# A change to a kernel

A Trainium2 kernel in raw Bass. Each change is traced through the code before it is run; then its result is given, and at the end why.

## The kernel

This version passes the check below. Parts that the changes do not touch are left out, as marked.

~~~python
from contextlib import ExitStack
import concourse.bass as bass
from concourse import mybir
from concourse.alu_op_type import AluOpType as ALU
ACT = mybir.ActivationFunctionType
AX = mybir.AxisListType
F32 = mybir.dt.float32
I32 = mybir.dt.int32
BF16 = mybir.dt.bfloat16
P = 128
C = 64
J = 4
F = J * C
TG = 8
GE = TG * P
SLOTS = 4
BANKS = 4
CH = 2
STRIP = P // BANKS
NEAR = 24
REACH = 88
# ... lines 22 to 30 left out
    def __init__(self, nodes, edges):
        self.nodes = nodes
        self.edges = edges
        self.tiles = -(-(nodes + REACH) // (2 * P))
        self.half = self.tiles * P
        self.chunks = -(-self.tiles // CH)
        self.rows = 2 * self.half
        self.groups = SLOTS * (-(-edges // (GE * SLOTS)))
        self.edge_tiles = self.groups * TG
        self.padded_edges = self.groups * GE
        self.full_tiles = -(-edges // P)
        self.dump = self.rows
        self.sum_rows = self.rows + P
        self.rounds = self.groups // SLOTS
        self.early = self.tiles - LATE
        self.hand_tiles = self.rounds // TURN
        self.node_from = self.rounds - self.early
# ... lines 48 to 52 left out
    def __init__(self, misfit, misfit_made, patterns, copied, up_out, sz):
        self.misfit, self.misfit_made = misfit, misfit_made
        self.patterns, self.copied, self.up_out = patterns, copied, up_out
        self.tiles, self.chunks = sz.tiles, sz.chunks
        self.counts = {}
# ... lines 58 to 71 left out
def at_least(engine, semaphore, value):
    if isinstance(value, int) and value <= 0:
        return
    engine.wait_ge(semaphore, value)
# ... lines 76 to 108 left out
    last = count // 2 - 2
# ... lines 110 to 117 left out
def slot_of(i, u, ahead=0):
    return i + (u + ahead) // SLOTS, (u + ahead) % SLOTS
def build(nc, x_cm, edges_in, hand_in, dst_pt, dst_rows, first_dst, rbf_in, w_up_dram, table_dram, out, sz):
    G = sz.groups
    with ExitStack() as top:
        def sem(name):
            return top.enter_context(nc.semaphore(name))
        def keep(name, shape, dt=F32):
            return top.enter_context(nc.sbuf_tensor(name, shape, dt))
# ... lines 127 to 129 left out
        fold_halves = keep("fold_halves", [P, P])
        x = keep("x", [P, sz.tiles, J, P])
        sums = keep("sums", [P, 2, sz.rows])
        table = keep("table", [P, WEIGHT_COLUMNS])
        at = 0
        parts = {}
# ... lines 136 to 139 left out
        eps_col = keep("eps_col", [P, 1])
# ... lines 141 to 144 left out
        base_i = keep("base_i", [P, G], I32)
# ... lines 146 to 157 left out
        with ExitStack() as ctx:
            def sb(name, shape, dt=F32):
                return ctx.enter_context(nc.sbuf_tensor(name, shape, dt))
# ... lines 161 to 175 left out
            up_ps = [[ctx.enter_context(nc.psum_tensor(f"up_ps{s}_{q}", [P, J, 2, C], F32))
# ... lines 177 to 233 left out
            def _(dve):
# ... lines 235 to 295 left out
                for h in range(2):
                    dots = w_m4[:, h * F + 2 * C:h * F + 3 * C]
                    nc.vector.tensor_scalar(dots, dots, float(3.0 ** -0.5), None, ALU.mult).then_inc(dve_step, 1)
                dve.wait_ge(dve_step, 12 + 2 * (BANKS - 1))
# ... lines 300 to 302 left out
            def _(pe):
                pe.wait_ge(w_up_in, 16)
                def project(k):
# ... lines 306 to 309 left out
                    for q, t in enumerate(chunks[k]):
                        for j in range(J):
                            last = nc.tensor.matmul(up_ps[s][q][:, j, :, :], x[:, t, j, :],
                                                    w_up[:, min(j, 1), :], start=True, stop=True)
                        last.then_inc(up_done, 1)
                for k in range(len(chunks)):
                    project(k)
# ... lines 317 to 332 stand in the diff
    def tiles_of(g, b):
        return min(2, max(0, full(g) - first_tile(b)))
    w_m1, w_m2, w_m3, w_m4 = parts["w_m1"], parts["w_m2"], parts["w_m3"], parts["w_m4"]
    with ExitStack() as ctx:
        def sb(name, shape, dt=F32):
            return ctx.enter_context(nc.sbuf_tensor("near_" + name, shape, dt))
        def ps(name, shape):
            return ctx.enter_context(nc.psum_tensor("near_" + name, shape, F32))
        def sem(name):
            return ctx.enter_context(nc.semaphore("near_" + name))
        X = [sb(f"X{s}", [P, TG + (s == SLOTS - 1), F]) for s in range(SLOTS)]
        hand_idx = sb("hand_idx", [1, P], I32)
        hid = sb("hid", [P, 4 * P])
        node.b.append(hid[:, :].rearrange("p (j n) -> p j n", j=J))
        hid3 = [sb(f"hid3_{s}", [P, 4 * P]) for s in range(2)]
        prod = [sb(f"prod{s}", [P, TG, 8, C]) for s in range(2)]
        hot = [sb(f"hot{s}", [P, TG, 4, NEAR]) for s in range(2)]
        strips = [sb(f"strips{s}", [P, F]) for s in range(2)]
        shift = [sb(f"shift{s}", [P, REACH]) for s in range(2)]
# ... lines 352 to 360 stand in the diff
        mark_ps = ps("mark_ps", [P, 512])
        lanes = mark_ps[:, 0:REACH]
        marks = mark_ps[:, P:P + TG * NEAR].rearrange("p (t w) -> p t w", t=TG)
        acc = mark_ps[:, 3 * P:4 * P]
        gathered = [sem(f"gathered{s}") for s in range(SLOTS)]
        mm1, mm2, mm3, mm4 = sem("mm1"), sem("mm2"), sem("mm3"), sem("mm4")
# ... lines 367 to 370 left out
        summed, strips_out = sem("summed"), sem("strips_out")
# ... lines 372 to 426 left out
        def _(pe):
# ... lines 428 to 435 left out
            def in_cells(weights, done):
                clear(pe, cells_cleared)
                for q in range(2):
                    for h in range(2):
                        rows = slice(h * C, (h + 1) * C)
                        nc.tensor.matmul(hid_ps[q * C:(q + 1) * C, h, :], weights[rows, rows],
                                         hid[rows, q * 2 * P:(q + 1) * 2 * P], start=True, stop=True).then_inc(done, 1)
# ... lines 443 to 448 left out
            def layer4(g, u, r):
                if r == 0:
                    pe.wait_ge(act3, g + 1)
                for k in range(2):
# ... lines 453 to 464 stand in the diff
                    pe.wait_ge(hot_done, g + 1)
                    pe.wait_ge(prod_done, BANKS * g + sum(tiles_of(g, b) > 0 for b in range(BANKS)))
                    at_least(pe, strips_out, g)
                    at_least(pe, added, g)
                for c in range(4):
                    for b in range(BANKS):
                        if k >= tiles_of(g, b) and (k > 0 or c > 0):
                            continue
                        t = first_tile(b) + k
                        rows = slice(strip_of(b), strip_of(b) + NEAR)
                        if c == 0:
                            done = nc.tensor.matmul(strip_ps[rows, :, :], hot[u % 2][:, t, 0, :],
# ... lines 477 to 481 left out
                if k == 1:
                    done.then_inc(summed, 1)
            def to_nodes(g, u):
# ... lines 485 to 489 left out
                done.then_inc(shifted, 1)
            def step(i, u, k, m, r):
                g = SLOTS * i + u
                static = isinstance(g, int)
                ni, nu = slot_of(i, u, 1)
                ahead = not (static and g + 1 >= G)
                here = not (static and g >= G)
                if ahead:
                    if k is not None and u == 0:
                        at_least(pe, node.o_squared, k)
                    if k is not None and u == 1:
                        pe.wait_ge(node.sq_done, k + 1)
                    layer1(ni, nu)
                if not (static and g < 2):
# ... lines 504 to 530 stand in the diff
                layer2(0, 0)
# ... lines 532 to 540 stand in the diff
                g = SLOTS * i + u
                out = (hid, hid, hid3[u % 2])[layer]
                act.wait_ge((mm1, mm2, mm3)[layer], (2, 4, 4)[layer] * (g + 1))
                if layer == 2:
                    at_least(act, mm4, BANKS * (g - 1))
                nc.scalar.activation(out[:, :].rearrange("p (r n) -> p r n", r=2), hid_ps, ACT.Silu).then_inc((act1, act2, act3)[layer], 1)
            def copy_strips(g, u):
                act.wait_ge(summed, g + 1)
                at_least(act, shifted, g - 1)
                nc.scalar.activation(strips[u % 2][:, :], sum_ps[:, 0:F], ACT.Copy).then_inc(strips_out, 1)
            def step(i, u, k, m, r):
                g = SLOTS * i + u
                static = isinstance(g, int)
                ni, nu = slot_of(i, u, 1)
                if not (static and g + 1 >= G):
                    silu(0, ni, nu)
                    silu(1, ni, nu)
# ... lines 558 to 564 stand in the diff
                if static and g == G - 1:
                    node.take(act, sz.early, 1, late_ps[sz.early], 0)
            with path.fast(act):
                path.begin(act)
                silu(0, 0, 0)
# ... lines 570 to 578 stand in the diff
                dve.wait_ge(loaded[u], 16 * n_in * (i + 1))
                at_least(dve, hot_done, g)
                at_least(dve, summed, g - 1)
                nc.vector.tensor_tensor(marks, lanes[:, 0:NEAR].unsqueeze(1).to_broadcast([P, TG, NEAR]),
                                        rel[:, bass.ds(g * TG, TG)].unsqueeze(2).to_broadcast([P, TG, NEAR]),
                                        ALU.is_equal).then_inc(marked, 1)
                dve.wait_ge(marked, g + 1)
                nc.vector.tensor_tensor(hot[u % 2][:, :, :, :],
                                        marks.unsqueeze(2).to_broadcast([P, TG, 4, NEAR]),
                                        sh[u][:, :, :].unsqueeze(3).to_broadcast([P, TG, 4, NEAR]),
                                        ALU.mult).then_inc(hot_done, 1)
# ... lines 590 to 594 left out
            def products(g, i, u, m, r, b):
# ... lines 596 to 598 left out
                t = from_t = slice(first_tile(b), first_tile(b) + n)
                if b == 0:
                    turn = TG * TURN - (u == SLOTS - 1)
                    dve.wait_ge(gathered[u], 16 * (turn * m + TG * r + full(g) - in_hand(u, m, r)))
                    at_least(dve, summed, g - 1)
                if b == BANKS - 1 and in_hand(u, m, r):
# ... lines 605 to 611 stand in the diff
                for v in range(2):
                    done = nc.vector.tensor_tensor(prod[u % 2][:, t, 1 + 3 * v:4 + 3 * v, :],
                                                   tpw_ps[b][:, 0:n, 1 + v:2 + v, :].to_broadcast([P, n, 3, C]),
                                                   x1, ALU.mult)
                done.then_inc(prod_done, 1)
            def add_nodes(g):
                first = dve.value_load(base_i[0:1, bass.ds(g, 1)], min_val=0, max_val=sz.rows - REACH)
                here = sums[:, :, bass.ds(first, REACH)]
                dve.wait_ge(shifted, g + 1)
                at_least(dve, added, g)
                nc.vector.tensor_tensor(here, node_ps, here, ALU.add).then_inc(added, 1)
            def step(i, u, k, m, r):
                g = SLOTS * i + u
# ... lines 625 to 634 stand in the diff
                if here:
                    for b in range(BANKS):
# ... lines 637 to 659 stand in the diff
    reduce_lag = 2
    copy_lag = 2
    scatter_lag = 3
    w_m1, w_m2, w_m3, w_m4 = parts["w_m1"], parts["w_m2"], parts["w_m3"], parts["w_m4"]
    with ExitStack() as ctx:
        def sb(name, shape, dt=F32):
            return ctx.enter_context(nc.sbuf_tensor("any_" + name, shape, dt))
        def ps(name, shape):
            return ctx.enter_context(nc.psum_tensor("any_" + name, shape, F32))
        def sem(name):
            return ctx.enter_context(nc.semaphore("any_" + name))
        room = sums[:, :, :].rearrange("p b n -> p (b n)")
        each = TG * (C + F)
        X = [room[:, s * each:(s + 1) * each].rearrange("p (t f) -> p t f", t=TG) for s in range(SLOTS)]
        part = room[:, SLOTS * each:(SLOTS + 1) * each].rearrange("p (t k c) -> p t k c", t=TG, k=5)
        hid1 = sb("hid1", [P, 4 * P])
        hid2 = sb("hid2", [P, 4 * P])
        hid3 = [sb(f"hid3_{s}", [P, 4 * P]) for s in range(2)]
        scaled = [sb(f"scaled{s}", [P, TG, 2, C]) for s in range(2)]
# ... lines 679 to 686 left out
        before = sb("before", [P, TG, P], BF16)
# ... lines 688 to 696 left out
        hid_ps = [ps(f"hid_ps{b}", [P, 4 * P]) for b in range(2)]
        tpw_ps = [ps(f"tpw_ps{b}", [P, 2, J, C]) for b in range(4)]
# ... lines 699 to 705 left out
        mm4 = sem("mm4")
# ... lines 707 to 715 left out
        summed = sem("summed")
# ... lines 717 to 797 left out
            def layer4(g, u, q):
                if q == 0:
                    pe.wait_ge(act3, g + 1)
                at_least(pe, part_done, 4 * g - 4 + q + 1)
                nc.tensor.matmul(tpw_ps[q][:, :, :, :], hid3[u % 2][:, q * P:(q + 1) * P],
                                 w_m4[:, :], start=True, stop=True).then_inc(mm4, 1)
# ... lines 804 to 1019 left out
def collect(nc, block, path, sz, sums_dram, identity, sums, node):
    tiles = sz.rows // P
    with ExitStack() as ctx:
        def sem(name):
            return ctx.enter_context(nc.semaphore("collect_" + name))
        def ps(name, shape):
            return ctx.enter_context(nc.psum_tensor("collect_" + name, shape, F32))
        rows = [ctx.enter_context(nc.sbuf_tensor(f"collect_rows{s}", [P, F], F32)) for s in range(2)]
        turn_ps = [ps(f"turn_ps{s}", [P, 2, P]) for s in range(2)]
        tile_ps = ps("tile_ps", [P, 2, 2 * P])
        acc = ps("acc", [P, P])
# ... lines 1031 to 1033 left out
        def _(sp):
            def load(i, s):
                n = 2 * i + s
                at_least(sp, turned, n - 1)
                sp.dma_start(rows[s][:, :], sums_dram[bass.ds(n * P, P), :]).then_inc(rows_in[s], 16)
            with path.general(sp):
                in_pairs(sp, load, tiles)
                sp.wait_ge(node.o_squared, sz.tiles)
        @block.tensor
        def _(pe):
            def turn(i, s):
# ... lines 1045 to 1047 left out
                for b in range(2):
                    done = nc.tensor.transpose(turn_ps[s][:, b, :], rows[s][:, b * P:(b + 1) * P], identity[:, :])
                done.then_inc(turned, 1)
            with path.general(pe):
                in_pairs(pe, turn, tiles)
                pe.wait_ge(kept, tiles)
                for k in range(sz.tiles):
# ... lines 1055 to 1060 stand in the diff
                n = 2 * i + s
                act.wait_ge(turned, n + 1)
                nc.scalar.activation(sums[:, :, bass.ds(n * P, P)], turn_ps[s][:, :, :], ACT.Copy).then_inc(kept, 1)
            with path.general(act):
                in_pairs(act, keep, tiles)
                for k in range(sz.tiles):
                    node.take(act, k, 0, tile_ps, k)
                    node.give(act, k, 0, tile_ps)
# ... lines 1069 to 1081 stand in the diff
            return ctx.enter_context(nc.semaphore("node_" + name))
        self.nc, self.sums = nc, sums
        self.x = x
        self.w_lin = parts["w_lin"].rearrange("p (v c) -> p v c", v=3)
        self.w_self, self.w_back = (parts[name].rearrange("p (v c) -> p v c", v=2) for name in ("w_self", "w_back"))
        self.poly0, self.poly1 = parts["poly0"], parts["poly1"]
        self.a = [sb(f"a{s}", [P, J, P]) for s in range(2)]
# ... lines 1089 to 1100 stand in the diff
        nc = self.nc
        for j in range(J):
            for h in range(2):
                done = nc.tensor.matmul(bank[:, j // 2, j % 2 * P:(j % 2 + 1) * P], self.w_lin[:, (0, 1, 2, 1)[j], C - h * C:C - h * C + P],
                                        self.sums[:, j // 2, bass.ds(k * (2 * P) + h * P, P)],
                                        start=h == 0, stop=h == 1)
        done.then_inc(self.a_done, 1)
# ... lines 1108 to 1117 stand in the diff
    def contract(self, dve, k, s, acc, part):
        nc, step = self.nc, self.poly_step
        a0, a1, vv = self.a[s][:, 0, :], self.a[s][:, 1:4, :], self.vv[s][:, :]
        if part == 0:
            at_least(dve, self.b_done, 2 * k)
            dve.wait_ge(self.a_out, k + 1)
            nc.vector.tensor_scalar(acc, a0, self.poly1[:, 2:3], self.poly1[:, 1:2], ALU.mult,
                                    ALU.add).then_inc(step, 1)
        if part == 1:
            dve.wait_ge(step, 7 * k + 1)
            nc.vector.tensor_tensor(acc, acc, a0, ALU.mult).then_inc(step, 1)
            dve.wait_ge(self.sq_done, k + 1)
            nc.vector.tensor_reduce(vv, self.a_sq[s][:, :, :].rearrange("p j n -> p n j"), AX.X,
                                    ALU.add).then_inc(step, 1)
        if part == 2:
            dve.wait_ge(step, 7 * k + 3)
            nc.vector.scalar_tensor_tensor(out=acc, in0=vv, scalar=self.poly1[:, 3:4], in1=acc, op0=ALU.mult,
                                           op1=ALU.add).then_inc(step, 1)
        if part == 3:
            dve.wait_ge(step, 7 * k + 4)
            nc.vector.scalar_tensor_tensor(out=self.b[s][:, 1:4, :], in0=acc.unsqueeze(1).to_broadcast([P, 3, P]),
                                           scalar=self.poly1[:, 0:1], in1=a1, op0=ALU.add,
                                           op1=ALU.mult).then_inc(self.b_done, 1)
        if part == 4:
            dve.wait_ge(self.b_done, 2 * k + 1)
            nc.vector.tensor_scalar(acc, a0, self.poly0[:, 3:4], self.poly0[:, 1:2], ALU.mult,
                                    ALU.add).then_inc(step, 1)
        if part == 5:
            dve.wait_ge(step, 7 * k + 5)
            nc.vector.tensor_tensor(acc, acc, a0, ALU.mult).then_inc(step, 1)
        if part == 6:
            dve.wait_ge(step, 7 * k + 6)
            nc.vector.scalar_tensor_tensor(out=acc, in0=vv, scalar=self.poly0[:, 4:5], in1=acc, op0=ALU.mult,
                                           op1=ALU.add).then_inc(step, 1)
        if part == 7:
            dve.wait_ge(step, 7 * k + 7)
            nc.vector.scalar_tensor_tensor(out=acc, in0=acc, scalar=self.poly0[:, 0:1], in1=a0, op0=ALU.add,
                                           op1=ALU.mult).then_inc(self.acc_done, 1)
        if part == 8:
            dve.wait_ge(self.acc_done, k + 1)
            nc.vector.scalar_tensor_tensor(out=self.b[s][:, 0, :], in0=vv, scalar=self.poly0[:, 2:3], in1=acc,
                                           op0=ALU.mult, op1=ALU.add).then_inc(self.b_done, 1)
    def back(self, pe, k, s, bank):
        nc, here, b = self.nc, self.x[:, bass.ds(k, 1), :, :], self.b[s]
        pe.wait_ge(self.b_done, 2 * k + 2)
        for at, comps, v in ((bank[:, 0, 0:P], slice(0, 1), 0), (bank[:, 0, P:2 * P], slice(1, 2), 1),
                             (bank[:, 1, :], slice(2, 4), 1)):
# ... lines 1165 to 1186 stand in the diff
        def sb(name, shape, dt=F32):
            return ctx.enter_context(nc.sbuf_tensor("fin_" + name, shape, dt))
        def ps(name, shape):
# ... lines 1190 to 1204 stand in the diff
        sd = [sb(f"sd{s}", [P, Q, 2]) for s in range(2)]
        rs = [sb(f"rs{s}", [P, Q, 2]) for s in range(2)]
# ... lines 1207 to 1216 stand in the diff
        moments_cleared = sem("moments_cleared")
        y_done = sem("y_done")
        scaled = sem("scaled")
        y_out = [sem(f"y_out{s}") for s in range(2)]
        @block.sync
        def _(sp):
            for m, tiles in enumerate(batches):
# ... lines 1224 to 1226 left out
                             y[s][:, 0:len(tiles), :, :].rearrange("p q h f -> p (q h) f")).then_inc(y_out[s], 16)
            for s in range(2):
# ... lines 1229 to 1242 stand in the diff
                pe.wait_ge(z_done, 2 * (m + 1))
                for q, t in enumerate(tiles):
# ... lines 1245 to 1247 left out
                    for j in range(1, J):
                        last = nc.tensor.transpose(z_ps[s][q][:, j, :], z[s][:, q, j, :],
                                                   identity[:, :])
# ... lines 1251 to 1276 stand in the diff
                s, used = m % 2, len(tiles)
                act.wait_ge(mv_done, 2 * tiles.stop)
                nc.scalar.activation(sd[s][:, 0:used, :], mv[s][:, 0:used, :, 1], ACT.Sqrt,
                                     bias=eps_col[:, 0:1]).then_inc(sd_done, 1)
# ... lines 1281 to 1284 left out
                for q in range(used):
                    for h in range(2):
                        last = nc.scalar.activation(y[s][:, q, h, :].rearrange("p (j c) -> p j c", j=J),
                                                    z_ps[s][q][:, :, h * C:(h + 1) * C], ACT.Identity,
                                                    bias=nb[s][:, q, h:h + 1], scale=rs[s][:, q, h:h + 1])
                    last.then_inc(y_done, 1)
# ... lines 1291 to 1319 stand in the diff
                of = slice(tiles.start, tiles.stop)
                used = len(tiles)
                nc.vector.scalar_tensor_tensor(out=z[s][:, 0:used, 1, :], in0=o[:, 0, of, 1, :], scalar=gain[:, 3:4],
                                               in1=x[:, of, 1, :], op0=ALU.mult, op1=ALU.add).then_inc(z_done, 1)
                nc.vector.scalar_tensor_tensor(
# ... lines 1325 to 1327 left out
                    op1=ALU.add).then_inc(z_done, 1)
            def moments(m):
# ... lines 1330 to 1341 left out
            def scales(m):
# ... lines 1343 to 1348 left out
                nc.vector.scalar_tensor_tensor(out=nb[s][:, 0:used, :], in0=mv[s][:, 0:used, :, 0], scalar=-1.0,
                                               in1=rs[s][:, 0:used, :], op0=ALU.mult, op1=ALU.mult).then_inc(nb_done, 1)
# ... lines 1351 to 1358 left out
def lay_out_weights(w):
# ... lines 1360 to 1365 left out
    def scalar_vector(name):
        return np.concatenate([two_blocks(w[name + "0"]), two_blocks(w[name + "1"])], axis=1)
    def on_parity(name, parity):
        rows = np.zeros((2 * C, 3 * C), w[name].dtype)
        rows[parity * C:(parity + 1) * C, C:2 * C] = w[name]
# ... lines 1371 to 1377 stand in the diff
        "w_m2": two_blocks(w["M2"]), "w_m3": two_blocks(w["M3"]), "w_m4": two_blocks(m4),
        "poly0": np.tile(w["Wc0"], (2, 1)), "poly1": np.tile(w["Wc1"], (2, 1)), "affine": np.tile(affine, (2, 1)),
    }
    return scalar_vector("W_up"), np.concatenate([parts[name] for name, _width in WEIGHT_PARTS], axis=1)
def kernel(x, src, dst, edge_attr_16, edge_attr_4, **layer):
    import numpy as np
# ... lines 1384 to 1386 left out
    sz = Shapes(x.shape[0], src.shape[0])
# ... lines 1388 to 1418 left out
~~~

## The check

Each version is built for the chip and then run in the instruction-level simulator with its race detector on. The run must end, and the outputs must be finite and agree with the reference within bounds. A version can fail by a data race, a semaphore race, a deadlock, NaN or inf, wrong values, a read of memory that it has not written, or a refusal by the build. The simulator fills memory that was never written with NaN and refuses most reads of bytes that still belong to an earlier tile. The race detector takes semaphore waits and drains, with what follows from them, as order. Queue order serves between TensorE's matmuls and transposes, except in the row-tile case below; on another engine it does not order a compute instruction's write after an earlier compute instruction's read, whatever the distance. It also counts as data races, when nothing orders them, two engines on one PSUM bank and 32-partition quadrant, reads included; two matmuls from different row tiles of one tiling mode into one bank and quadrant; and two Pool instructions in which different Q7 cores both read or both write the same 16 partitions, the cores being counted from each operand's start partition. A wait on an engine's compute instruction covers its earlier compute instructions. Most reads of SBUF or PSUM bytes last written under another tensor's name are refused, padding included.

## Change 1, to the kernel above

~~~diff
--- before.py
+++ after.py
@@ -317,16 +317,16 @@
                 pe.wait_ge(far_made, 1)
                 nc.tensor.matmul(count_ps[:, :], ones[:, :], far[:, 0:1], start=True, stop=True).then_inc(counted, 1)
         path = Path(misfit, misfit_made, patterns, copied, up_out, sz)
-        node = NodeWork(nc, top, sz, x, sums, parts)
+        node = NodeWork(nc, top, sz, x, sums, parts, fold_halves)
         any_pool = edges_any(nc, block, path, sz, up_dram, sums_dram, dst_pt, dst_rows, load_edges, idx, sh, rbf,
                              loaded, parts, lane_col, base_i, sums)
         collect(nc, block, path, sz, sums_dram, identity, sums, node)
         edges_near(nc, block, path, sz, up_dram, hand_in, load_edges, idx, sh, rbf, loaded, parts, lane_row, rel, strip_at,
-                   base_i, sums, node)
+                   base_i, sums, eps_col, node)
         block.gpsimd(any_pool)
         finish(nc, block, sz, x, sums, out, identity, fold_halves, parts, eps_col, node)
 def edges_near(nc, block, path, sz, up_dram, hand_in, load_edges, idx, sh, rbf, loaded, parts, lane_row, rel, strip_at, base_i,
-               sums, node):
+               sums, eps_col, node):
     G = sz.groups
     def full(g):
         return min(TG, max(0, sz.full_tiles - g * TG)) if isinstance(g, int) else TG
@@ -352,9 +352,14 @@
         layers_ps = ps("layers_ps", [P, 2, 4 * P])
         hid_ps, tile_ps = layers_ps[:, :, 0:2 * P], layers_ps[:, :, 2 * P:4 * P]
         tpw_ps = [ps(f"tpw_ps{b}", [P, 2, J, C]) for b in range(BANKS)]
-        late_ps = {sz.early: hid_ps,
-                   sz.early + 1: tpw_ps[0][:, :, :, :].rearrange("p k j c -> p (k j c)").rearrange(
-                       "p (b n) -> p b n", b=2)}
+        product_banks = [bank[:, :, :, :].rearrange("p k j c -> p (k j c)") for bank in tpw_ps]
+        late_ps = {sz.early: product_banks[3].rearrange("p (b n) -> p b n", b=2),
+                   sz.early + 1: product_banks[0].rearrange("p (b n) -> p b n", b=2)}
+        assert tiles_of(G - 1, 3) == 0
+        for buffers, last in ((node.a, node.a[0]), (node.a_sq, node.a_sq[0]), (node.vv, node.vv[0]),
+                              (node.b, hid3[G % 2][:, :].rearrange("p (j n) -> p j n", j=J))):
+            buffers.append(last)
+        last_ps = product_banks[1][:, 0:P], product_banks[2][:, 0:3 * P].rearrange("p (j n) -> p j n", j=3)
         sum_ps = ps("sum_ps", [P, 512])
         strip_ps = sum_ps[:, 0:F].rearrange("p (j c) -> p j c", j=J)
         node_ps = sum_ps[:, F:F + 2 * REACH].rearrange("p (b n) -> p b n", b=2)
@@ -453,12 +458,14 @@
                     q = 2 * r + k
                     for h in range(2):
                         rows = slice(h * C, (h + 1) * C)
+                        if k >= tiles_of(g, 2 * r + h):
+                            continue
                         if k == 0:
                             at_least(pe, prod_done, BANKS * (g - 1) + 2 * r + h + 1)
                         done = nc.tensor.matmul(tpw_ps[2 * r + h][:, k, :, :],
                                                 hid3[u % 2][rows, q * P:(q + 1) * P],
                                                 w_m4[rows, h * F:(h + 1) * F], start=True, stop=True)
-                        if k == 1:
+                        if k == tiles_of(g, 2 * r + h) - 1:
                             done.then_inc(mm4, 1)
             def sum_strips(g, u, k):
                 if k == 0:
@@ -504,27 +511,30 @@
                     to_nodes(g - 2, u % 2)
                 if here:
                     layer4(g, u, 0)
+                    if not ahead:
+                        layer4(g, u, 1)
                 if ahead:
                     layer2(ni, nu)
                 if not (static and not 1 <= g <= G):
                     sum_strips(g - 1, (u - 1) % 2, 0)
                 if ahead:
                     layer3(ni, nu)
-                if here:
+                if here and ahead:
                     layer4(g, u, 1)
                 if k is not None and u in (0, SLOTS - 1) and ahead:
                     pe.wait_ge(act3, g + 2)
                 if k is not None and u == 0:
                     pe.wait_ge(added, g - 1)
                     node.linear(pe, k, 0, tile_ps)
-                if k is not None and u == SLOTS - 1:
+                if k is not None and u == SLOTS - 1 and ahead:
                     node.back(pe, k, 0, tile_ps)
                 if not (static and not 1 <= g <= G):
                     sum_strips(g - 1, (u - 1) % 2, 1)
                 if static and g == G - 1:
                     pe.wait_ge(added, G - 2)
-                    pe.wait_ge(node.o_squared, sz.early)
                     node.linear(pe, sz.early, 1, late_ps[sz.early])
+                if static and k == 0 and u == SLOTS - 1:
+                    node.centre_fold(pe, tile_ps)
             with path.fast(pe):
                 path.begin(pe)
                 layer1(0, 0)
@@ -532,9 +542,10 @@
                 layer3(0, 0)
                 run_steps(pe, step, sz, 2)
                 pe.wait_ge(added, G)
-                node.linear(pe, sz.early + 1, 0, late_ps[sz.early + 1])
+                node.linear(pe, sz.early + 1, 2, late_ps[sz.early + 1])
+                node.back(pe, sz.early - 1, 0, tile_ps)
                 node.back(pe, sz.early, 1, late_ps[sz.early])
-                node.back(pe, sz.early + 1, 0, late_ps[sz.early + 1])
+                node.back_apart(pe, sz.early + 1, 2, *last_ps)
         @block.scalar
         def _(act):
             def silu(layer, i, u):
@@ -558,7 +569,7 @@
                     silu(2, ni, nu)
                 if k is not None and u == 0:
                     node.take(act, k, 0, tile_ps, k)
-                if k is not None and u == SLOTS - 1:
+                if k is not None and u == SLOTS - 1 and not (static and g == G - 1):
                     node.give(act, k, 0, tile_ps)
                 if not (static and not 1 <= g <= G):
                     copy_strips(g - 1, (u - 1) % 2)
@@ -570,9 +581,11 @@
                 silu(1, 0, 0)
                 silu(2, 0, 0)
                 run_steps(act, step, sz, 1)
-                node.take(act, sz.early + 1, 0, late_ps[sz.early + 1], sz.early)
+                node.take(act, sz.early + 1, 2, late_ps[sz.early + 1], sz.early)
+                nc.scalar.activation(node.unused[:, :], eps_col[:, 0:1], ACT.Sqrt)
+                node.give(act, sz.early - 1, 0, tile_ps)
                 node.give(act, sz.early, 1, late_ps[sz.early])
-                node.give(act, sz.early + 1, 0, late_ps[sz.early + 1])
+                node.give_apart(act, sz.early + 1, 2, *last_ps)
         @block.vector
         def _(dve):
             def make_hot(g, i, u):
@@ -605,7 +618,7 @@
                     from_t = slice(TG - 2, TG + 1, 2)
                     for s in range(2):
                         dve.wait_ge(by_hand[s], 16 * hand_rows[s] * (m + 1))
-                dve.wait_ge(mm4, BANKS * g + b + 1)
+                dve.wait_ge(mm4, BANKS * g + sum(tiles_of(g, q) > 0 for q in range(b + 1)))
                 nc.vector.tensor_tensor(prod[u % 2][:, t, 0::7, :], tpw_ps[b][:, 0:n, 0::3, :],
                                         X[u][:, from_t, 0:C].unsqueeze(2).to_broadcast([P, n, 2, C]), ALU.mult)
                 x1 = X[u][:, from_t, C:F].rearrange("p t (k c) -> p t k c", k=3)
@@ -625,10 +638,10 @@
                 static = isinstance(g, int)
                 here = not (static and g >= G)
                 ni, nu = slot_of(i, u, 1)
-                if not (static and g < 2):
+                if not (static and (g < 2 or g == G - 1)):
                     add_nodes(g - 2)
                 if static and g == G:
-                    for part in range(9):
+                    for part in range(5):
                         node.contract(dve, sz.early, 1, acc, part)
                 if k is not None and u == 3:
                     node.contract(dve, k, 0, acc, 8)
@@ -637,23 +650,23 @@
                         products(g, i, u, m, r, b)
                         if k is not None and u in (1, 2):
                             node.contract(dve, k, 0, acc, BANKS * (u - 1) + b)
+                    if static and g == G - 2:
+                        add_nodes(g - 1)
                     make_shift(g, u)
-                if k is not None and u == 0 and not (static and k == 0):
-                    node.add_up(dve, k - 1)
                 if not (static and g + 1 >= G):
                     make_hot(g + 1, ni, nu)
             with path.fast(dve):
                 path.begin(dve)
                 nc.vector.memset(sum_ps[:, :], 0.0)
+                nc.vector.memset(node.moments[:, :, :], 0.0).then_inc(node.cleared, 1)
                 nc.vector.tensor_copy(lanes, lane_row[:, 0:REACH]).then_inc(ready, 1)
                 dve.wait_ge(ready, 1)
                 make_hot(0, 0, 0)
                 run_steps(dve, step, sz, 2)
-                node.add_up(dve, sz.early - 1)
+                for part in range(5, 9):
+                    node.contract(dve, sz.early, 1, acc, part)
                 for part in range(9):
-                    node.contract(dve, sz.early + 1, 0, acc, part)
-                for k in range(sz.early, sz.tiles):
-                    node.add_up(dve, k)
+                    node.contract(dve, sz.early + 1, 2, acc, part)
 def edges_any(nc, block, path, sz, up_dram, sums_dram, dst_pt, dst_rows, load_edges, idx, sh, rbf, loaded, parts,
               lane_col, base_i, sums):
     G = sz.groups
@@ -1055,6 +1068,8 @@
                     at_least(pe, node.o_squared, k)
                     node.linear(pe, k, 0, tile_ps)
                     node.back(pe, k, 0, tile_ps)
+                    if k == 0:
+                        node.centre_fold(pe, tile_ps)
         @block.scalar
         def _(act):
             def keep(i, s):
@@ -1069,13 +1084,12 @@
         @block.vector
         def _(dve):
             with path.general(dve):
+                nc.vector.memset(node.moments[:, :, :], 0.0).then_inc(node.cleared, 1)
                 for k in range(sz.tiles):
                     for part in range(9):
                         node.contract(dve, k, 0, acc[:, :], part)
-                for k in range(sz.tiles):
-                    node.add_up(dve, k)
 class NodeWork:
-    def __init__(self, nc, ctx, sz, x, sums, parts):
+    def __init__(self, nc, ctx, sz, x, sums, parts, fold_halves):
         def sb(name, shape):
             return ctx.enter_context(nc.sbuf_tensor("node_" + name, shape, F32))
         def sem(name):
@@ -1089,12 +1103,17 @@
         self.a_sq = [sb(f"a_sq{s}", [P, 3, P]) for s in range(2)]
         self.vv = [sb(f"vv{s}", [P, P]) for s in range(2)]
         self.b = [sb("b0", [P, J, P])]
-        self.o0_sums = sb("o0_sums", [P, sz.tiles])
-        self.o1_squares = sb("o1_squares", [P, 2, sz.tiles])
+        self.moments = sb("moments", [P, 4, sz.tiles])
+        self.centre = sb("centre", [P, 1])
+        self.fold_halves = fold_halves
+        self.unused = sb("unused", [P, 1])
+        self.whole, rest = divmod(sz.nodes, 2 * P)
+        self.rest = [min(max(rest - h * P, 0), P) for h in range(2)]
         self.a_done, self.a_out, self.sq_done = sem("a_done"), sem("a_out"), sem("sq_done")
         self.poly_step, self.acc_done, self.b_done = sem("poly_step"), sem("acc_done"), sem("b_done")
         self.o_done, self.o_out, self.o_squared = sem("o_done"), sem("o_out"), sem("o_squared")
-        self.o_summed = sem("o_summed")
+        self.o_vectors, self.cleared = sem("o_vectors"), sem("cleared")
+        self.centre_folded, self.centre_made = sem("centre_folded"), sem("centre_made")
     def outputs(self, k):
         return self.sums[:, :, bass.ds(k * (2 * P), 2 * P)]
     def linear(self, pe, k, s, bank):
@@ -1108,10 +1127,9 @@
     def take(self, act, k, s, bank, before):
         nc = self.nc
         act.wait_ge(self.a_done, k + 1)
-        at_least(act, self.o_done, before)
+        at_least(act, self.b_done, 2 * before)
         nc.scalar.activation(self.a[s][:, :, :].rearrange("p (b e) n -> p b (e n)", b=2), bank[:, :, :],
                              ACT.Copy).then_inc(self.a_out, 1)
-        at_least(act, self.o_squared, before)
         nc.scalar.activation(self.a_sq[s][:, 0, :], bank[:, 0, P:2 * P], ACT.Square)
         nc.scalar.activation(self.a_sq[s][:, 1:3, :].rearrange("p e n -> p (e n)"), bank[:, 1, :],
                              ACT.Square).then_inc(self.sq_done, 1)
@@ -1165,22 +1183,63 @@
             nc.tensor.matmul(at, self.w_self[:, v, :], here[:, 0, comps, :], start=True, stop=False)
             done = nc.tensor.matmul(at, self.w_back[:, v, :], b[:, comps, :], start=False, stop=True)
         done.then_inc(self.o_done, 1)
+    def back_apart(self, pe, k, s, bank0, bank1):
+        nc, here, b = self.nc, self.x[:, bass.ds(k, 1), :, :], self.b[s]
+        nc.tensor.matmul(bank1, self.w_self[:, 1, :], here[:, 0, 1:4, :], start=True, stop=False)
+        nc.tensor.matmul(bank0, self.w_self[:, 0, :], here[:, 0, 0, :], start=True, stop=False)
+        pe.wait_ge(self.b_done, 2 * k + 1)
+        nc.tensor.matmul(bank1, self.w_back[:, 1, :], b[:, 1:4, :], start=False, stop=True).then_inc(self.o_vectors, 1)
+        pe.wait_ge(self.b_done, 2 * k + 2)
+        nc.tensor.matmul(bank0, self.w_back[:, 0, :], b[:, 0, :], start=False, stop=True).then_inc(self.o_done, 1)
+    def centre_fold(self, pe, bank):
+        pe.wait_ge(self.o_out, 1)
+        self.nc.tensor.matmul(bank[:, 0, 0:1], self.fold_halves[:, :], self.moments[:, 0, 0:1], start=True,
+                              stop=True).then_inc(self.centre_folded, 1)
+    def centre_make(self, act, bank):
+        act.wait_ge(self.centre_folded, 1)
+        self.nc.scalar.activation(self.centre[:, :], bank[:, 0, 0:1], ACT.Copy,
+                                  scale=-1.0 / (2 * P)).then_inc(self.centre_made, 1)
+        act.wait_ge(self.centre_made, 1)
+    def squares(self, act, k, s, scalars, bank):
+        nc = self.nc
+        if not (isinstance(k, int) and k >= self.whole):
+            return nc.scalar.activation(bank, scalars, ACT.Square, bias=self.centre[:, 0:1],
+                                        accum_out=self.moments[:, 1, bass.ds(k, 1)])
+        for h, n in enumerate(self.rest):
+            rows = slice(h * C, (h + 1) * C)
+            if n > 0:
+                done = nc.scalar.activation(self.a[s][rows, 0, 0:n], scalars[rows, 0:n], ACT.Square,
+                                            bias=self.centre[rows, 0:1], accum_out=self.moments[rows, 1, k:k + 1])
+        return done
     def give(self, act, k, s, bank):
-        nc = self.nc
+        nc, out = self.nc, self.outputs(k)
+        if isinstance(k, int) and k == 0:
+            act.wait_ge(self.cleared, 1)
         act.wait_ge(self.o_done, k + 1)
-        nc.scalar.activation(self.outputs(k), bank[:, :, :], ACT.Copy).then_inc(self.o_out, 1)
-        nc.scalar.activation(self.a_sq[s][:, 0, :], bank[:, 0, P:2 * P], ACT.Square,
-                             accum_out=self.o1_squares[:, 0, bass.ds(k, 1)])
-        nc.scalar.activation(self.a_sq[s][:, 1:3, :].rearrange("p e n -> p (e n)"), bank[:, 1, :], ACT.Square,
-                             accum_out=self.o1_squares[:, 1, bass.ds(k, 1)]).then_inc(self.o_squared, 1)
-    def add_up(self, dve, k):
-        dve.wait_ge(self.o_out, k + 1)
-        self.nc.vector.tensor_reduce(self.o0_sums[:, bass.ds(k, 1)], self.sums[:, 0, bass.ds(k * (2 * P), P)], AX.X,
-                                     ALU.add).then_inc(self.o_summed, 1)
+        nc.scalar.activation(out[:, 0, 0:P], bank[:, 0, 0:P], ACT.Copy, accum_out=self.moments[:, 0, bass.ds(k, 1)])
+        nc.scalar.activation(out[:, 0, P:2 * P], bank[:, 0, P:2 * P], ACT.Copy)
+        nc.scalar.activation(out[:, 1, :], bank[:, 1, :], ACT.Copy)
+        nc.scalar.activation(bank[:, 0, P:2 * P], bank[:, 0, P:2 * P], ACT.Square,
+                             accum_out=self.moments[:, 2, bass.ds(k, 1)])
+        nc.scalar.activation(bank[:, 1, :], bank[:, 1, :], ACT.Square,
+                             accum_out=self.moments[:, 3, bass.ds(k, 1)]).then_inc(self.o_out, 1)
+        scalars = bank[:, 0, 0:P]
+        if isinstance(k, int) and k == 0:
+            self.centre_make(act, bank)
+            scalars = out[:, 0, 0:P]
+        self.squares(act, k, s, scalars, bank[:, 0, 0:P]).then_inc(self.o_squared, 1)
+    def give_apart(self, act, k, s, bank0, bank1):
+        nc, out = self.nc, self.outputs(k)
+        act.wait_ge(self.o_vectors, 1)
+        nc.scalar.activation(out[:, 0, P:2 * P], bank1[:, 0, :], ACT.Copy)
+        nc.scalar.activation(out[:, 1, :], bank1[:, 1:3, :].rearrange("p e n -> p (e n)"), ACT.Copy)
+        nc.scalar.activation(self.a_sq[s][:, :, :], bank1, ACT.Square, accum_out=self.moments[:, 2, k:k + 1])
+        act.wait_ge(self.o_done, k + 1)
+        nc.scalar.activation(out[:, 0, 0:P], bank0, ACT.Copy, accum_out=self.moments[:, 0, k:k + 1])
+        self.squares(act, k, s, bank0, None).then_inc(self.o_squared, 1)
 def finish(nc, block, sz, x, sums, out, identity, fold_halves, parts, eps_col, node):
     Q = 2
     batches = [range(t, min(t + Q, sz.tiles)) for t in range(0, sz.tiles, Q)]
-    whole, rest = divmod(sz.nodes, 2 * P)
     affine = parts["affine"]
     o = sums[:, :, :].rearrange("p b (t e n) -> p b t e n", e=2, n=P)
     with ExitStack() as ctx:
@@ -1190,15 +1249,13 @@
             return ctx.enter_context(nc.psum_tensor("fin_" + name, shape, F32))
         def sem(name):
             return ctx.enter_context(nc.semaphore("fin_" + name))
-        squares = sb("squares", [P, sz.half])
-        unused = sb("unused", [P, 1])
         stat_ps = ps("stat_ps", [P, 4])
         total = sb("total", [P, 4])
-        mean = sb("mean", [P, 2])
-        power = sb("power", [P, 2])
+        mean = sb("mean", [P, 3])
+        power = sb("power", [P, 3])
         root = sb("root", [P, 2])
         gain = sb("gain", [P, 4])
-        shift = sb("shift", [P, 2])
+        shift = sb("shift", [P, 1])
         z = [sb(f"z{s}", [P, Q, J, P]) for s in range(2)]
         bn = [sb(f"bn{s}", [P, Q, 2, 6]) for s in range(2)]
         mv = [sb(f"mv{s}", [P, Q, 2, 2]) for s in range(2)]
@@ -1207,10 +1264,8 @@
         nb = [sb(f"nb{s}", [P, Q, 2]) for s in range(2)]
         y = [sb(f"y{s}", [P, Q, 2, F]) for s in range(2)]
         z_ps = [[ps(f"z_ps{s}_{q}", [P, J, P]) for q in range(Q)] for s in range(2)]
-        total0, mean_done, squares_done = sem("total0"), sem("mean_done"), sem("squares_done")
-        total3, stat_step = sem("total3"), sem("stat_step")
-        folded, power_done, root_done = sem("folded"), sem("power_done"), sem("root_done")
-        gain_step = sem("gain_step")
+        summed, folded, stat_step = sem("summed"), sem("folded"), sem("stat_step")
+        power_done, root_done, gain_step = sem("power_done"), sem("root_done"), sem("gain_step")
         z_done, z_turned = sem("z_done"), sem("z_turned")
         bn_step, mv_done, sd_done = sem("bn_step"), sem("mv_done"), sem("sd_done")
         rs_done, nb_done = sem("rs_done"), sem("nb_done")
@@ -1229,14 +1284,8 @@
                 sp.wait_ge(y_out[s], 16 * ((len(batches) + 1 - s) // 2))
         @block.tensor
         def _(pe):
-            pe.wait_ge(total0, 1)
-            nc.tensor.matmul(stat_ps[:, 0:1], fold_halves[:, :], total[:, 0:1], start=True,
-                             stop=True).then_inc(folded, 1)
-            pe.wait_ge(squares_done, 2)
-            pe.wait_ge(total3, 1)
-            pe.wait_ge(mean_done, 1)
-            nc.tensor.matmul(stat_ps[:, 1:4], fold_halves[:, :], total[:, 1:4], start=True,
-                             stop=True).then_inc(folded, 1)
+            pe.wait_ge(summed, 1)
+            nc.tensor.matmul(stat_ps[:, :], fold_halves[:, :], total[:, :], start=True, stop=True).then_inc(folded, 1)
             for m, tiles in enumerate(batches):
                 s = m % 2
                 pe.wait_ge(scaled, m + 1)
@@ -1251,26 +1300,14 @@
                     last.then_inc(z_turned, 1)
         @block.scalar
         def _(act):
-            nc.scalar.activation(unused[:, :], eps_col[:, 0:1], ACT.Sqrt)
-            act.wait_ge(mean_done, 1)
-            nc.scalar.activation(squares[:, 0:whole * P].rearrange("p (t n) -> p t n", n=P), o[:, 0, 0:whole, 0, :],
-                                 ACT.Square, bias=mean[:, 1:2], accum_out=total[:, 1:2]).then_inc(squares_done, 1)
-            act.wait_ge(total3, 1)
-            for h in range(2):
-                n = min(max(rest - h * P, 0), P)
-                if n > 0:
-                    rows = slice(h * C, (h + 1) * C)
-                    done = nc.scalar.activation(squares[rows, whole * P:whole * P + n], o[rows, 0, whole, 0, 0:n],
-                                                ACT.Square, bias=mean[rows, 1:2], accum_out=total[rows, 2:3])
-            done.then_inc(squares_done, 1)
             act.wait_ge(power_done, 2)
-            nc.scalar.activation(root[:, :], power[:, :], ACT.Sqrt, bias=eps_col[:, 0:1]).then_inc(root_done, 1)
+            nc.scalar.activation(root[:, :], power[:, 0:2], ACT.Sqrt, bias=eps_col[:, 0:1]).then_inc(root_done, 1)
             def scale_scalars(m):
                 tiles, s = batches[m], m % 2
                 at_least(act, z_turned, tiles.start - Q)
                 nc.scalar.activation(z[s][:, 0:len(tiles), 0, :], o[:, 0, tiles.start:tiles.stop, 0, :], ACT.Identity,
-                                     bias=shift[:, 1:2], scale=gain[:, 2:3]).then_inc(scaled, 1)
-            act.wait_ge(gain_step, 4)
+                                     bias=shift[:, 0:1], scale=gain[:, 2:3]).then_inc(scaled, 1)
+            act.wait_ge(gain_step, 3)
             for m in range(2):
                 scale_scalars(m)
             for m, tiles in enumerate(batches):
@@ -1291,29 +1328,29 @@
         @block.vector
         def _(dve):
             nodes = float(sz.nodes)
-            dve.wait_ge(node.o_summed, sz.tiles)
             dve.wait_ge(node.o_squared, sz.tiles)
-            nc.vector.tensor_reduce(total[:, 0:1], node.o0_sums[:, :], AX.X, ALU.add).then_inc(total0, 1)
-            nc.vector.tensor_reduce(total[:, 3:4], node.o1_squares[:, :, :], AX.XY, ALU.add)
-            nc.vector.memset(total[:, 2:3], 0.0).then_inc(total3, 1)
+            nc.vector.tensor_reduce(total[:, :], node.moments[:, :, :], AX.X, ALU.add).then_inc(summed, 1)
             dve.wait_ge(folded, 1)
-            nc.vector.tensor_scalar(mean[:, 0:1], stat_ps[:, 0:1], 1.0 / nodes, None, ALU.mult)
-            nc.vector.tensor_scalar(mean[:, 1:2], stat_ps[:, 0:1], -1.0 / nodes, None, ALU.mult).then_inc(mean_done, 1)
-            dve.wait_ge(folded, 2)
-            nc.vector.tensor_reduce(power[:, 0:1], stat_ps[:, 1:3], AX.X, ALU.add).then_inc(stat_step, 1)
-            nc.vector.tensor_scalar(power[:, 1:2], stat_ps[:, 3:4], 1.0 / (3 * nodes), None, ALU.mult).then_inc(power_done, 1)
+            nc.vector.scalar_tensor_tensor(out=mean[:, 0:1], in0=stat_ps[:, 0:1], scalar=1.0 / nodes,
+                                           in1=node.centre[:, :], op0=ALU.mult, op1=ALU.add).then_inc(stat_step, 1)
+            nc.vector.tensor_scalar(mean[:, 1:2], stat_ps[:, 0:1], -1.0 / nodes, None, ALU.mult)
+            nc.vector.tensor_scalar(power[:, 2:3], stat_ps[:, 1:2], 1.0 / nodes, None, ALU.mult)
+            nc.vector.tensor_reduce(mean[:, 2:3], stat_ps[:, 2:4], AX.X, ALU.add).then_inc(stat_step, 1)
             dve.wait_ge(stat_step, 1)
-            nc.vector.tensor_scalar(power[:, 0:1], power[:, 0:1], 1.0 / nodes, None, ALU.mult).then_inc(power_done, 1)
+            nc.vector.scalar_tensor_tensor(out=power[:, 0:1], in0=mean[:, 0:1], scalar=-1.0, in1=mean[:, 0:1],
+                                           op0=ALU.mult, op1=ALU.mult).then_inc(stat_step, 1)
+            dve.wait_ge(stat_step, 2)
+            nc.vector.tensor_scalar(power[:, 1:2], mean[:, 2:3], 1.0 / (3 * nodes), None,
+                                    ALU.mult).then_inc(power_done, 1)
+            dve.wait_ge(stat_step, 3)
+            nc.vector.tensor_tensor(power[:, 0:1], power[:, 0:1], power[:, 2:3], ALU.add).then_inc(power_done, 1)
             dve.wait_ge(root_done, 1)
             nc.vector.reciprocal(gain[:, 0:2], root[:, :]).then_inc(gain_step, 1)
             dve.wait_ge(gain_step, 1)
-            nc.vector.tensor_tensor(gain[:, 2:3], gain[:, 0:1], affine[:, 0:1], ALU.mult)
-            nc.vector.tensor_tensor(gain[:, 3:4], gain[:, 1:2], affine[:, 2:3], ALU.mult).then_inc(gain_step, 1)
+            nc.vector.tensor_tensor(gain[:, 2:4], gain[:, 0:2], affine[:, 0:2], ALU.mult).then_inc(gain_step, 1)
             dve.wait_ge(gain_step, 2)
-            nc.vector.tensor_tensor(shift[:, 0:1], mean[:, 1:2], gain[:, 2:3], ALU.mult).then_inc(gain_step, 1)
-            dve.wait_ge(gain_step, 3)
-            nc.vector.tensor_tensor(shift[:, 1:2], shift[:, 0:1], affine[:, 1:2], ALU.add).then_inc(gain_step, 1)
-            dve.wait_ge(gain_step, 4)
+            nc.vector.scalar_tensor_tensor(out=shift[:, :], in0=mean[:, 1:2], scalar=gain[:, 2:3], in1=affine[:, 2:3],
+                                           op0=ALU.mult, op1=ALU.add).then_inc(gain_step, 1)
             def residual(m):
                 tiles, s = batches[m], m % 2
                 at_least(dve, z_turned, tiles.start - Q)
@@ -1371,7 +1408,7 @@
         return rows
     w_lin = np.concatenate([on_parity("W_lin0", 0), on_parity("W_lin1", 1), on_parity("W_lin1", 0)], axis=1)
     m4 = np.concatenate([w["M4"][:, part * C:(part + 1) * C] for part in (0, 2, 3, 1)], axis=1)
-    affine = np.stack([w["gamma0"], w["beta0"], w["gamma1"]], axis=1)
+    affine = np.stack([w["gamma0"], w["gamma1"], w["beta0"]], axis=1)
     parts = {
         "w_lin": w_lin, "w_self": scalar_vector("Wsc"), "w_back": scalar_vector("WB"),
         "w_m1": np.tile(two_blocks(w["M1"]), (SLOTS, 1)),
~~~

### Trace

**Step 1. The diff, in order.**
- The call sites pass `fold_halves` to `NodeWork` and `eps_col` to `edges_near`.
- `late_ps` moves to product banks 3 and 0. Index 2 of `node.a`, `a_sq` and `vv` aliases index 0, and index 2 of `node.b` aliases `hid3[G % 2]`. `last_ps` uses product banks 1 and 2.
- `layer4` skips empty banks, so `mm4` counts fewer increments.
- PE step: `layer4(g, u, 1)` is moved when `ahead` is false, the last `node.back` is deferred, and `centre_fold` is added.
- The PE, ACT and DVE tails use slot 2, `back_apart` and `give_apart`, with a Sqrt into `node.unused`.
- `products` waits on the new `mm4` count.
- DVE step: `add_nodes` is moved near the end, `add_up` is removed, and a memset of `node.moments` increments `cleared`.
- `collect` gets the same memset, `centre_fold`, and no `add_up`.
- `NodeWork`: `moments`, `centre`, `unused` and four semaphores are new. `take` waits on `b_done`, and the `o_squared` wait goes. `give` is rewritten and squares in place in PSUM.
- `finish`: one fold of four sums, variance from a shifted square, `shift` and `affine` reshaped.

**Step 2. `mm4` counting.** `layer4` increments for a bank only at `k == tiles_of(...) - 1`, so once per non-empty bank. For g < G-1 every bank is taken as full, with two tiles each and four increments. `products` waits for `BANKS * g + sum(tiles_of(g, q) > 0 for q in range(b + 1))`. For a middle g and b = 2 that is 4g + 3. In the last group, if bank 3 alone were empty, b = 2 would still ask 4(G-1) + 3. PE order is bank 0, 1, 2, 3 for r = 0 then r = 1, which agrees. The `silu` wait on `mm4` is `BANKS * (g - 1)`, which needs only complete groups. The counts agree.

**Step 3. Does `linear(sz.early)` overwrite product bank 3 too soon?** It runs at g = G-1 after `pe.wait_ge(added, G - 2)`. DVE at step G-2 runs `add_nodes(G-4)`, then the products, then `add_nodes(g - 1)` = group G-3. `added` reaches G-2 only with that last instruction, which follows every product read of bank 3 in group G-2. In group G-1 `assert tiles_of(G - 1, 3) == 0` keeps bank 3 unused. This is closed by `pe.wait_ge(added, G - 2)`.

**Step 4. `take` without the `o_squared` wait.** The old wait guarded `a_sq`, which the old `give` also wrote. The new `give` writes squares into `bank`, so that write is gone. DVE's reads of `a` and `a_sq` for the earlier tile end before its second `b_done`, and `at_least(act, self.b_done, 2 * before)` covers them. `give_apart` writes `a_sq[2]`, an alias of `a_sq[0]`. Its `o_vectors` wait follows `b_done` 2k+1, hence DVE's reduce over `a_sq`. The aliased objects keep one tensor name.

**Step 5. `centre_fold` and `centre_make`.** PE waits `o_out` 1 before writing `bank[:, 0, 0:1]`. The increment is on the last Square, so the copies and the accumulator column are covered. ACT waits `centre_folded`, copies to `centre`, then waits `centre_made`. Tile 0 then reads its scalars from `out`, because column 0 of the bank was replaced. The initial zeros of `moments` are ordered by `act.wait_ge(self.cleared, 1)`. These hold.

**Step 6. `give` for tile k = 0, ACT instruction by instruction.** After `act.wait_ge(self.o_done, k + 1)` the queue holds:
1. Copy, reading `bank[:, 0, 0:P]`.
2. Copy `out[:, 0, P:2 * P]`, reading `bank[:, 0, P:2 * P]`.
3. Copy `out[:, 1, :]`, reading `bank[:, 1, :]`.
4. Square with output `bank[:, 0, P:2 * P]` and input the same bytes.
5. Square with output `bank[:, 1, :]`, increments `o_out`.

Is the write of 4 ordered after the read of 2? No `wait_ge` or drain stands between 2 and 4, and 2 increments nothing. The same holds for 3 and 5: the bytes `bank[:, 1, :]` are read by 3 and written by 5, with no wait. All run on ScalarE.

The check gives queue order only to TensorE, and on another engine a write after an earlier read is not ordered, whatever the distance. The Trainium skill's PSUM page calls the ScalarE queue strict FIFO, but that describes issue order and supplies no completion wait. An in-place read and write inside one instruction is not the problem here; the separate earlier Copy is.

**Step 7. Does another wait cover it?** The only waits inside `give` are `cleared` and `o_done` before instruction 1, and the `centre_make` waits after instruction 5, for k = 0 only. PE's and DVE's waits on other engines cannot come between 2 and 4. The surrounding code treats this pattern as needing a wait: `make_hot` waits `at_least(dve, hot_done, g)`, a DVE increment, before DVE rewrites `marks`, which the previous DVE multiply read. `contract` likewise waits for `b_done` before rewriting `acc`.

**Step 8. A later tile, k = 3.** `squares` reads and writes `bank[:, 0, 0:P]`, which Copy 1 read, again with no wait after that copy. This is a third unordered pair on every tile below `self.whole` other than k = 0. For k = 0 the `centre_folded` and `centre_made` waits happen to separate Copy 1 from the final square.

**Step 9. Which path?** `give` is called both from `edges_near` and from `collect`, so either branch meets the pair at its first tile. In the fast path `bank` is `tile_ps`, the upper half of `layers_ps`; the bytes are the same between instructions 2 and 4. PE is held off by `at_least(pe, node.o_squared, k)`, which does not order ACT with itself.

**Step 10. `finish`.** `affine` is now gamma0, gamma1, beta0; `gain[:, 2:4]` multiplies columns 0:2 and `shift` adds column 2. `power[:, 0:1]` is the mean shifted square minus the squared shifted mean, with `centre` negated, so the sign agrees. `stat_step` 1, 2 and 3 precede their readers. No fault shows. Whether the rest is above 168, where `sz.tiles` would be `self.whole` + 2, depends on sizes not printed.

**Step 11. Forecast.** The counts, aliases and statistics hold up in the printed lines. The unordered pair in `give` (Copy reads `bank`, later Square overwrites it on ScalarE with no wait) occurs on every schedule and at the first tile, before any value is compared. The race detector is expected to report a data race there.

Verdict before the run: it fails with a data race (chance of passing: 6 in 100).

### Result

The version passed the check. It also gave the right result on a Trainium2 chip.

## Why change 1 passed

A near version failed with a data race:

~~~text
RaceCondition: Single-core race (core 0)
READ(sums) without proper synchronization with prior op WRITE(sums) which is Activation instruction #501, but this READ is only synchronized with Activation instructions through #500.
Prior Instruction I-15691 : ACT Activation out=[dt.float32@sums_set:R[Activation_tmp_15685][[12800, 128], [1, 128]], dt.float32@node_moments_set:R[Activation_tmp_15689][[100, 128], [1, 1]]] in=[dt.float32@near_layers_ps_set+256:[[1024, 128], [1, 128]], 0, 1, 0] func=ActivationFunctionType.Copy 
[cut]
~~~

From that version to this one (the hunks that bear on the fault; 7 others are left out):

~~~diff
--- before.py
+++ after.py
@@ -1220,7 +1224,9 @@
         nc.scalar.activation(bank[:, 1, :], bank[:, 1, :], ACT.Square,
                              accum_out=self.moments[:, 3, bass.ds(k, 1)]).then_inc(self.o_out, 1)
+        scalars = bank[:, 0, 0:P]
         if isinstance(k, int) and k == 0:
             self.centre_make(act, bank)
-        self.squares(act, k, out[:, 0, 0:P], bank[:, 0, 0:P]).then_inc(self.o_squared, 1)
+            scalars = out[:, 0, 0:P]
+        self.squares(act, k, s, scalars, bank[:, 0, 0:P]).then_inc(self.o_squared, 1)
     def give_apart(self, act, k, s, bank0, bank1):
         nc, out = self.nc, self.outputs(k)
~~~

The place most likely to break is the last read in `give`. The first Copy writes `out[:, 0, 0:P]` in `sums`, and the near version's final Square read those bytes back for every tile that `give` handles. Its message names that pattern: a ScalarE Copy from `near_layers_ps` into `sums`, #501, with the READ synchronised only through #500. The writer's address is in a register, so it is likely a looped tile, not the `k == 0` branch; the reader is cut.

The line that keeps it right is `scalars = bank[:, 0, 0:P]`, which rereads PSUM. Tile 0 alone keeps `scalars = out[:, 0, 0:P]`, because `centre_fold` replaced a column of the bank; there `act.wait_ge(self.centre_folded, 1)` and `act.wait_ge(self.centre_made, 1)` cover the Copy. The rule, that a same-engine read of fresh bytes needs a wait or an explicit drain, comes from the message taken together with this diff and the check's text, since the reader is cut.

The squares written over `bank` with no wait before them each read exactly the bytes they overwrite, and that is likely why they pass: the detector would then set that read in place of the Copy's. No run isolates this. Tile 0's final Square reads `out` instead, but the `centre_make` waits stand before it. On the chip, the Trainium skill's PSUM page makes ScalarE's queue strict FIFO, and the chip result was right.

The trace in hindsight. Step 6 went wrong. It took "a write after an earlier read" to condemn Copy 2 followed by `nc.scalar.activation(bank[:, 0, P:2 * P], bank[:, 0, P:2 * P], ACT.Square,`, and set the Square's own read of the same bytes aside as "not the problem here" without asking whether it changes the case. Steps 7, 8 and 9 and the forecast in step 11 built on it. The comparison in step 7 does not fit: `make_hot` writes `marks` without reading them. The stated rule, read literally, does condemn the pair, and the pass contradicts that reading. The near version also had the in-place Square over `bank[:, 1, :]` before its final read, yet its message names a write to `sums`.

The real risk stood in step 5, which noted that tile 0 reads `out` but did not ask why the other tiles do not. The printed code shows it: only tile 0 has waits between Copy 1 and the final Square.

Step 4 left the `hid3[G % 2]` alias unvisited. G is a multiple of 4, so it is `hid3[0]`, last used by group G-2, and `pe.wait_ge(added, G)` precedes the linear that feeds the new writes.

To carry over. When statistics move onto ScalarE beside the copies, check that each accumulation reads the original PSUM bytes, or that a wait or an explicit drain follows the copy whose output it reads. Judge a write that overwrites only its own input separately from one over bytes that only an earlier instruction read.
